# A change to a kernel

A Trainium2 kernel in raw Bass. Each change is traced through the code before it is run; then its result is given, and at the end why.

## The inputs

From the reference program:

~~~python
kernel_name = 'mk_metaformer_d2_conv_nhwc768_r4_4c4161'
~~~

The reference program's inputs, by name, type and shape:

~~~text
x: float32 [8, 16, 16, 192]
L0_conv_qkv_w: float32 [576, 192]
L0_conv_qkv_b: float32 [576]
L0_conv_proj_w: float32 [192, 192]
L0_conv_proj_b: float32 [192]
L0_conv_rel_pos_h: float32 [27, 16]
L0_conv_rel_pos_w: float32 [27, 16]
L0_ffn_in_weight: float32 [768, 192]
L0_ffn_in_bias: float32 [768]
L0_ffn_out_weight: float32 [768, 192]
L1_conv_w1: complex64 [4, 48, 48]
L1_conv_b1: complex64 [4, 48]
L1_conv_w2: complex64 [4, 48, 48]
L1_conv_b2: complex64 [4, 48]
L1_conv_Wb: float32 [192, 192]
L1_conv_bb: float32 [192]
L1_ffn_gate_w: float32 [8, 192]
L1_ffn_w1: float32 [8, 192, 768]
L1_ffn_b1: float32 [8, 768]
L1_ffn_w2: float32 [8, 768, 192]
L1_ffn_b2: float32 [8, 192]
~~~

## The kernel

This version passes the check below. Parts that the changes do not touch are left out, as marked.

~~~python
from contextlib import ExitStack
import concourse.bass as bass
from concourse import mybir
F32 = mybir.dt.float32
BF16 = mybir.dt.bfloat16
I32 = mybir.dt.int32
ALU = mybir.AluOpType
ACT = mybir.ActivationFunctionType
X = mybir.AxisListType.X
ds = bass.ds
P = 128
NIMG = 8
SIDE = 16
TOK = SIDE * SIDE
NTOK = NIMG * TOK
NT = NTOK // P
D = 192
C = 96
WS = 14
WIN = WS * WS
NH = 12
HD = 16
NPAIR = NH // 2
MAINC = WS * SIDE
EDGE = TOK - WIN
PAD0 = P
PAD1 = WIN - PAD0
KBLK = TOK + PAD1
KCOLS = PAD0 + NIMG * KBLK
HALF = 64
KROWS = HALF + 48
# ... lines 32 to 35 left out
HT = HID // P
FREQ = SIDE * (SIDE // 2 + 1)
FT = FREQ // 2
NE = 8
NTILE = 39
# ... lines 41 to 53 left out
MAX_BANKS = (0, 1, 7)
SCORE_BANKS = (2, 3, 4)
LINKS = 31
EARLY = 9
INVERT_AT = 2
TURN_AT = 6
REL_BANKS = ((0, 1, 7, 4), (5, 6, 2, 3), (4, 2, 3, 5), (6, 4, 2, 3))
# ... lines 61 to 65 left out
def metaformer(nc, a, out):
    with ExitStack() as ctx:
        def sb(name, shape, dt=F32, stack=ctx):
            return stack.enter_context(nc.sbuf_tensor(name, shape, dt))
        def sem(name):
            return ctx.enter_context(nc.semaphore(name))
        def dram(name, shape, dt=F32):
            return nc.dram_tensor(name, shape, dt, kind="Internal").ap()
        ps = ctx.enter_context(nc.psum_tensor("ps", [P, 8, 512], F32))
        q_d = [dram(f"q_d{k}", (D, NTOK), dt) for k, dt in enumerate((F32, BF16))]
        k_d = [dram(f"k_d{k}", (D, KCOLS), dt) for k, dt in enumerate((F32, BF16))]
        rel_d = [[dram(f"rel{r}_d{k}", (NH * WS, NTOK), dt) for r in "hw"] for k, dt in enumerate((F32, BF16))]
        o_d = dram("o_d", (D, NTOK))
        xs_d = dram("xs_d", (FREE + P, DX))
        x = sb("x", [P, NT, D])
        ident = sb("ident", [P, P])
        stat = sb("stat", [P, NT, 6])
        mv = sb("mv", [P, NT, 2])
        rstd = sb("rstd", [P, NT])
        spare = sb("spare", [1, 16])
        att = ExitStack()
        v_all = sb("v_all", [P, 2 * NIMG + NIMG + 1, D], stack=att)
        bv = sb("bv", [P, D], stack=att)
        vp = sb("vp", [P, 2, 2 * NIMG + NIMG + 1, 2, 32], stack=att)
        qa = sb("qa", [KROWS, 2, NTOK], stack=att)
        qb = sb("qb", [KROWS, 2, NTOK], BF16, stack=att)
        ka = sb("ka", [KROWS, 2, KCOLS], stack=att)
        kb = sb("kb", [KROWS, 2, KCOLS], BF16, stack=att)
        negm = sb("negm", [P, 2, 32], stack=att)
        nege = sb("nege", [P, 2, 8], stack=att)
        mrow = sb("mrow", [16, 2, WIN], stack=att)
        erow = sb("erow", [8, 2, P], stack=att)
# ... lines 98 to 107 stand in the diff
        rel4 = sb("rel4", [P, 2, WS, 4 * WS], stack=pre)
        rels = sb("rels", [8 * WS, 2, NTOK], stack=pre)
        xt1 = sb("xt1", [P, NIMG, 2, KBLK], stack=pre)
        wqkv = sb("wqkv", [P, WQKV], stack=pre)
        lowr = sb("lowr", [8 * WS, 2, NTOK], BF16, stack=pre)
        pre.close()
        pt = sb("pt", [98, 8, 2 * WIN], stack=att)
        pte = sb("pte", [P, 2, 2, NIMG * EDGE], stack=att)
        ot = sb("ot", [P, 2, 512], stack=att)
        ott = sb("ott", [P, 512], stack=att)
        onr = sb("onr", [P, 512], stack=att)
        rinv = sb("rinv", [P, 16], stack=att)
        att.close()
        def memory(offset, end):
            pos = [offset]
            def place(name, shape, dt=F32):
                t = nc.alloc_sbuf_tensor_at(name, shape, dt, offset=pos[0])
                size = 4
                for n in shape[1:]:
# ... lines 127 to 141 left out
        ao = up("ao", [C + 1, 2, NTOK])
# ... lines 143 to 148 left out
        idft = up("idft", [FT, 2, 2, TOK])
# ... lines 150 to 152 left out
        xnp = up("xnp", [P, 4, 4, HALF])
# ... lines 154 to 171 left out
        places = down("places", [P, NT])
# ... lines 173 to 189 left out
        add_wait = down("add_wait_i", [P, 40], I32)
        wrow = down("wrow", [P, 2])
        rows3 = down("rows3", [P, 4, DX])
        carry4 = down("carry4", [1, 1])
        xtm = down("xtm", [C, 2, 512])
        xst = down("xst", [P, 2, 2, P])
# ... lines 196 to 204 stand in the diff
                 "n_stat n_aggr n_var n_sd n_inv g_n g_t g_xt g_ps gchain g_exp g_both g_col g_rank g_run g_slot g_tab sc0 sc1 "
                 "tchain free_in res_out0 res_out1 "
                 "xs_in0 xs_in1 xs_in2 xs_in3 e_t e_xt e_wc e_h e_g e_y e_yb e_place e_wd e_w e_ys added0 added1")
        s = {n: sem(n) for n in names.split()}
        from_one = ("o_ok t_exp pv o_out res t4 f_ps "
                    "a_x a_y2 a_out e_ys").split()
        block = ctx.enter_context(nc.Block())
        def rel_done(eng, r):
            eng.wait_ge(s[("relh_ok", "relw_ok")[r % 2]], (8, 5, 16, 11)[r])
        def keys_stored(eng):
# ... lines 215 to 220 stand in the diff
        def rel_copies(eng, copy, r):
            kind = r % 2
            out_ = rels[:, kind, :].rearrange("p (b t) -> p b t", b=NIMG)
            for j in range(4):
                eng.wait_ge(s["rel_ps"], 4 * r + j + 1)
                bank = ps[0:8 * WS, REL_BANKS[r][j], :]
                if kind == 0:
                    rows = bank.rearrange("p (r x) -> p r x", r=4)
                    n = NIMG * WS
                    copy(out_[:, :, 4 * WS * j:4 * WS * (j + 1)].rearrange("p b (r w) -> p r b w", r=4),
                         rows[:, :, 0:n].rearrange("p r (b w) -> p r b w", b=NIMG), "relh_ok")
                    copy(out_[:, :, MAINC + 8 * j:MAINC + 8 * (j + 1)].rearrange("p b (r w) -> p r b w", r=4),
                         rows[:, :, n:P].rearrange("p r (b w) -> p r b w", b=NIMG), "relh_ok")
                else:
                    cols = bank.rearrange("p (r b h) -> p r b h", r=4, b=NIMG)
                    full = out_[:, :, 0:MAINC].rearrange("p b (h w) -> p w b h", w=WS)
                    if j < 3:
                        copy(full[:, 4 * j:4 * j + 4], cols, "relw_ok")
                    else:
                        copy(full[:, 12:14], cols[:, 0:2], "relw_ok")
                        copy(out_[:, :, MAINC:].rearrange("p b (h w) -> p w b h", w=2), cols[:, 2:4], "relw_ok")
        def last_rel_copies(eng, copy, r):
            kind = r % 2
            eng.wait_ge(s[f"rel_out{kind}"], 32)
            for j in range(4):
                jj, g = j // 2, j % 2
                out_ = rels[0:4 * WS, kind, g * NTOK // 2:(g + 1) * NTOK // 2].rearrange("p (b t) -> p b t", b=4)
                eng.wait_ge(s["rel_ps"], 4 * r + j + 1)
                bank = ps[0:4 * WS, REL_BANKS[r][j], :]
                if kind == 0:
                    rows = bank.rearrange("p (r x) -> p r x", r=8)
                    n = 4 * WS
                    copy(out_[:, :, 8 * WS * jj:8 * WS * (jj + 1)].rearrange("p b (r w) -> p r b w", r=8),
                         rows[:, :, 0:n].rearrange("p r (b w) -> p r b w", b=4), "relh_ok")
                    copy(out_[:, :, MAINC + 16 * jj:MAINC + 16 * (jj + 1)].rearrange("p b (r w) -> p r b w", r=8),
                         rows[:, :, n:HALF].rearrange("p r (b w) -> p r b w", b=4), "relh_ok")
                else:
                    cols = bank.rearrange("p (r b h) -> p r b h", r=8, b=4)
                    full = out_[:, :, 0:MAINC].rearrange("p b (h w) -> p w b h", w=WS)
                    if jj == 0:
                        copy(full[:, 0:8], cols, "relw_ok")
                    else:
                        copy(full[:, 8:14], cols[:, 0:6], "relw_ok")
                        copy(out_[:, :, MAINC:].rearrange("p b (h w) -> p w b h", w=2), cols[:, 6:8], "relw_ok")
        def key_cols(b):
            return PAD0 + b * KBLK
        def head(e):
            return slice(e * HALF, e * HALF + AUG)
        def gate_bank(group):
            return 6 if group == GROUPS - 1 else 0
        def rank_bank(group):
            return 7 if group == GROUPS - 1 else 5
        @block.sync
        def _(sp):
            for name in from_one:
                sp.sem_inc(s[name], 1)
# ... lines 277 to 291 stand in the diff
                sp.dma_start(k_d[low][P:D, 0:PAD0], pad[0:HALF, 1, :]).then_inc(s["kp_out"], 16)
            for i in range(NIMG):
                u = i % 2
                cols = slice(PAD0 + i * KBLK, PAD0 + (i + 1) * KBLK)
                sp.wait_ge(s["k1_low"], 2 * i + 2)
                for low, src in enumerate((kst, lowk)):
                    sp.dma_start(k_d[low][0:P, cols], src[:, u, 0, :]).then_inc(s[f"k1_out{u}"], 16)
                    sp.dma_start(k_d[low][P:D, cols], src[last_heads(i, True), u, 1, :]).then_inc(s[f"k1_out{u}"], 16)
            sp.dma_start(xs_d[FREE:, :], a["free_rows"]).then_inc(s["free_in"], 16)
            def store_rels(r):
                kind, rows = r % 2, (slice(0, 8 * WS), slice(8 * WS, 12 * WS))[r // 2]
                n = rows.stop - rows.start
                rel_done(sp, r)
                sp.dma_start(rel_d[0][kind][rows, :], rels[0:n, kind, :]).then_inc(s[f"rel_out{kind}"], 16)
                sp.wait_ge(s[f"low_ok{r}"], 1)
                sp.dma_start(rel_d[1][kind][rows, :], lowr[0:n, kind, :]).then_inc(s[f"rel_out{kind}"], 16)
            def load_pair(p, n, low, queries_keys=True, positions=True):
                Q, K = (qb, kb) if low else (qa, ka)
                for e in range(2):
                    r = e * HALF
                    sq = s[("lb" if low else "lf") + str(n)]
                    if queries_keys:
                        sp.dma_start(Q[r:r + HD, n, :], q_d[low][ds(HD * e + 2 * HD * p, HD), :]).then_inc(sq, 16)
                        sp.dma_start(K[r:r + HD, n, :], k_d[low][ds(HD * e + 2 * HD * p, HD), :]).then_inc(sq, 16)
                    if positions:
                        for kind in range(2):
                            sp.dma_start(Q[r + HD + WS * kind:r + HD + WS * (kind + 1), n, :],
                                         rel_d[low][kind][ds(WS * e + 2 * WS * p, WS), :]).then_inc(sq, 16)
            def max_rows(p, n):
                sp.wait_ge(s["m_row_ok"], 2 * p + 2)
                for e in range(2):
                    r = e * HALF + AUG - 1
                    row = qa[r:r + 1, n, :].rearrange("o (b t) -> o b t", b=NIMG)[:, :, 0:WIN]
                    sp.dma_start(row, mrow[8 * e:8 * e + 8, n, :]).then_inc(s["m_in"], 16)
                    row = qa[r:r + 1, n, :].rearrange("o (bp par t) -> o bp par t", bp=NIMG // 2, par=2)
                    sp.dma_start(row[:, :, :, WIN:],
# ... lines 328 to 336 stand in the diff
                    first = e * HALF + HD + WS * kind
                    sp.dma_start(qb[first:first + WS, 0, :], lowr[WS * e:WS * e + WS, kind, :]
                                 ).then_inc(s["lb0"], 16)
            store_rels(0)
# ... lines 341 to 348 stand in the diff
            load_pair(1, 1, 0)
            load_pair(2, 0, 1)
            for k in range(2):
                sp.wait_ge(s[f"rel_out{k}"], 64)
            def store_outputs(p, to_dram):
                sp.wait_ge(s["o_ok"], 1 + 2 * p + 2)
                for par in range(2):
                    for e in range(2):
                        r = HALF * par + 32 * e
                        src = ot[r:r + HD, :, :].rearrange("p k t -> p (k t)").rearrange("p (bp t) -> p bp t", bp=4)
                        if to_dram:
                            dst = o_d[HD * e + 2 * HD * p:HD * e + 2 * HD * p + HD, :]
                        else:
                            first = HD * e + 2 * HD * p - C
                            dst = ao[first:first + HD, 1, :]
                        dst = dst.rearrange("p (bp t) -> p bp t", bp=4)
                        sp.dma_start(dst[:, :, TOK * par:TOK * par + TOK], src).then_inc(s["o_out"], 16)
            for p in range(NPAIR - 1):
                n = p % 2
                if p > 0:
                    sp.wait_ge(s["t_ps"], 20 * p)
                    load_pair(p + 1, 1 - n, 0)
                    store_outputs(p - 1, True)
                max_rows(p + 1, 1 - n)
                if p + 3 < NPAIR:
                    sp.wait_ge(s["m_ps"], 20 * (p + 1) + 20)
                    load_pair(p + 3, 1 - n, 1)
# ... lines 376 to 379 left out
            for k in range(2):
                sp.wait_ge(s["o_ok"], 1 + 2 * (NPAIR - 1) + k + 1)
                for par in range(2):
                    for e in range(2):
                        r = HALF * par + 32 * e
                        rows = slice(C - 2 * HD + HD * e, C - HD + HD * e)
                        dst = ao[rows, 1, 4 * TOK * k:4 * TOK * (k + 1)].rearrange("p (q par t) -> p q par t", q=2, par=2)
                        sp.dma_start(dst[:, :, par, :], ot[r:r + HD, k, :].rearrange("p (q t) -> p q t", q=2)
# ... lines 388 to 391 left out
            for dst, name in ((gate, "gate"), (tri, "tri"), (rev, "rev"), (step128, "step128"),
                              (scan0, "scan0"), (first_slot, "first_slot"), (places, "places"), (add_base, "add_base")):
                sp.dma_start(dst[:], a[name]).then_inc(s["moe_in"], 16)
            sp.dma_start(ab2[:], a["ab2"].broadcast_to([FT, 4 * C])).then_inc(s["moe_in"], 16)
# ... lines 396 to 398 left out
            sp.dma_start(b2e[:].rearrange("p e d -> p (e d)"), a["b2e"].broadcast_to([P, NE * D])).then_inc(s["w3_in"], 16)
            for e in range(NE):
                sp.dma_start(xs_d[e * CAP:(e + 1) * CAP, :].rearrange("(t p) d -> p t d", p=P),
                             a["free_rows"].unsqueeze(1).broadcast_to([P, CAP // P, DX])).then_inc(s["free_in"], 16)
            sp.dma_start(out[NT], a["free_rows"][:, 0:D]).then_inc(s["res_out0"], 16)
            def store_residual(group):
                sp.wait_ge(s["res"], 1 + NT + 2 * group + 2)
# ... lines 406 to 409 left out
            def load_rows(j, b, first=None):
                if first is None:
                    first = first_slot_of(j)
                sp.dma_start(xs[:, b, :], xs_d[ds(first, P), :]).then_inc(s[f"xs_in{b}"], 16)
# ... lines 414 to 416 left out
            sp.wait_ge(s["sc0"], 16 * NT)
# ... lines 418 to 425 left out
            first = first_slot_of(EARLY)
            sp.wait_ge(s["sc1"], 16 * NT)
            sp.wait_ge(s["e_ys"], 1 + EARLY - XB + 1)
            load_rows(EARLY, EARLY % XB, first)
# ... lines 430 to 439 left out
                load_rows(j, j % XB)
        @block.gpsimd
        def _(pool):
            done = [0]
            def alone(ins):
                ins.then_inc(s["zero_ok"], 1)
# ... lines 446 to 477 stand in the diff
                        vp[0:rows, nbuf, lo:hi, :, 0:HD],
                        v_all[0:rows, lo:hi, ds(p * 32, 32)].rearrange("p k (e d) -> p k e d", e=2),
                        bv[0:rows, ds(p * 32, 32)].rearrange("p (e d) -> p e d", e=2).unsqueeze(1).broadcast_to(
                            [rows, hi - lo, 2, HD]), ALU.add
                    ).then_inc(s["v_pair"], 1)
                    pool.wait_ge(s["v_pair"], p * 2 + (1 if lo == 0 else 2))
            for r in (2, 3):
                rel_done(pool, r)
                pool.wait_ge(s["lb0"], 128)
# ... lines 487 to 489 left out
            pool.wait_ge(s["v1_ok"], 2 * NIMG)
            values(0, 0)
            values(1, 1)
            lates = [0]
            def late_op(ins):
                ins.then_inc(s["ones_ok"], 1)
# ... lines 496 to 502 stand in the diff
            late_op(nc.gpsimd.memset(xnp[:, :, :, BLK:], 1.0))
            nc.gpsimd.dma_start(wproj[0:C], a["wproj"][0:C]).then_inc(s["w2_in"], 16)
            nc.gpsimd.dma_start(wproj[C:C + 1], a["wproj"][C:C + 1]).then_inc(s["w2_in"], 16)
            for dst, name in ((wb, "wb"), (win, "win"), (wout, "wout"), (dft, "dft"), (idft, "idft"), (ab1, "ab1")):
                nc.gpsimd.dma_start(dst[:], a[name]).then_inc(s["w2_in"], 16)
# ... lines 508 to 510 left out
            late_op(nc.gpsimd.tensor_scalar(aw1[HALF:P, :, 0:BLK], aw1[HALF:P, :, 0:BLK], -1.0, None, ALU.mult))
            late_op(nc.gpsimd.tensor_scalar(aw2[HALF:CPLX, :, 0:BLK], aw2[HALF:CPLX, :, 0:BLK], -1.0, None, ALU.mult))
# ... lines 513 to 533 left out
            for j in range(NTILE):
# ... lines 535 to 540 left out
                if j >= 3:
                    first = pool.value_load(add_wait[0:1, j:j + 1], min_val=16, max_val=16 * NTILE)
                pool.wait_ge(s["e_ys"], 1 + j + 1)
                if j >= 3:
                    pool.wait_ge(s[f"added{1 - u}"], first)
# ... lines 546 to 558 left out
        def _(act):
            def copy(dst, src, done):
                nc.scalar.activation(dst, src, ACT.Copy).then_inc(s[done], 1)
# ... lines 562 to 568 left out
            def deviation(lo, hi):
                parts[0] += 1
                act.wait_ge(s["var_ok"], parts[0])
                nc.scalar.activation(rstd[:, lo:hi], rstd[:, lo:hi], ACT.Sqrt).then_inc(s["sd_ok"], 1)
            deviation(0, 4)
            def turned_image(i):
                act.wait_ge(s["t1"], i + 1)
                if i == NIMG - 1:
                    act.wait_ge(s["rel_ok"], 4)
                copy(xt1[:, i, :, 0:TOK], ps[:, i % 2, :].rearrange("p (c t) -> p c t", c=2), "xt1_ok")
            def queries(i):
                cols = slice(i * TOK, (i + 1) * TOK)
                rows = last_heads(i)
                act.wait_ge(s["q1_ps"], i + 1)
                nc.scalar.activation(qt[:, 0, cols], ps[:, 2 + 3 * (i % 2), 0:TOK], ACT.Identity, bias=bqk[:, 0:1]
                                     ).then_inc(s["q1_ok"], 1)
                act.wait_ge(s["b1_ps"], i + 1)
                nc.scalar.activation(qt[rows, 1, cols], ps[rows, 3 + 3 * (i % 2), 0:TOK], ACT.Identity,
                                     bias=bqk[rows, 1:2]).then_inc(s["q1_ok"], 1)
                act.wait_ge(s["q1_ok"], 2 * i + 2)
                copy(lowq[:, 0, cols], qt[:, 0, cols], "q1_low")
# ... lines 590 to 606 stand in the diff
            last_rel_copies(act, copy, 3)
            def exps(p, n, more):
                for tu in range(20):
                    if tu == 2 * TURN_AT and more:
                        turn_max(p + 1, 1 - n)
                    act.wait_ge(s["t_ps"], 20 * p + tu + 1)
                    if tu < 4:
                        dst, src = pte[:, tu % 2, tu // 2, :], ps[:, SCORE_BANKS[tu % 3], 0:NIMG * EDGE]
                    else:
                        dst, src = pt[:, (tu - 4) % 8, :], ps[0:98, SCORE_BANKS[tu % 3], 0:2 * WIN]
                    nc.scalar.activation(dst, src, ACT.Exp).then_inc(s["t_exp"], 1)
            def turn_max(p, n):
                act.wait_ge(s["m_turned"], p + 1)
                nc.scalar.activation(mrow[:, n, :], ps[0:16, MAX_BANKS[2], 0:WIN], ACT.Copy).then_inc(s["m_row_ok"], 1)
# ... lines 621 to 630 left out
            def turned_tokens(group):
                act.wait_ge(s["t4"], 1 + group + 1)
                for c in range(2):
                    copy(xt[:, c, :], ps[:, c, :], "xt4_ok")
            def turned_hidden(group):
                act.wait_ge(s["t4"], 1 + group + 1)
                for c in range(2):
                    copy(xh[:, c, :], ps[:, c, :], "xt4_ok")
# ... lines 639 to 727 left out
        def _(dve):
# ... lines 729 to 731 left out
            def normal(dst, t):
                return nc.vector.tensor_scalar(dst, x[:, ds(t, 1), :], mvf[:, ds(t * 2, 1)], rstd[:, ds(t, 1)],
                                               ALU.subtract, ALU.mult)
            parts, aggrs = [0], [0]
            def variances(n, lo, hi, eps):
                dve.wait_ge(s["stat_ok"], NT * (n - 1) + hi)
                for t in range(lo, hi):
                    nc.vector.bn_aggr(mv[:, t, :], stat[:, t, :]).then_inc(s["aggr_ok"], 1)
                aggrs[0] += hi - lo
                dve.wait_ge(s["aggr_ok"], aggrs[0])
                nc.vector.tensor_scalar(rstd[:, lo:hi], mv[:, lo:hi, 1], eps, None, ALU.add).then_inc(s["var_ok"], 1)
            def inv_std(lo, hi):
                parts[0] += 1
                dve.wait_ge(s["sd_ok"], parts[0])
                nc.vector.reciprocal(rstd[:, lo:hi], rstd[:, lo:hi]).then_inc(s["rstd_ok"], 1)
                dve.wait_ge(s["rstd_ok"], parts[0])
            nc.vector.memset(spare[:], 1.0).then_inc(s["spare_ok"], 1)
            def first_stats(j):
# ... lines 750 to 755 stand in the diff
            def normal_image(u, t):
                for k in range(2):
                    normal(xn1[:, u, k:k + 1, :], t + k).then_inc(s["n1"], 1)
            normal_image(0, 0)
# ... lines 760 to 765 stand in the diff
                nc.vector.tensor_copy(kpad[:, q, :], bias.broadcast_to([P, PAD0])).then_inc(s["pad_ok"], 1)
                nc.vector.tensor_copy(lowp[:, q, :], bias.broadcast_to([P, PAD0])).then_inc(s["pad_ok"], 1)
# ... lines 768 to 778 stand in the diff
                if i >= 2:
                    dve.wait_ge(s[f"k1_out{u}"], 64 * (i // 2))
                nc.vector.tensor_scalar(kst[:, u, 0, 0:TOK], ps[:, 4 + 3 * u, 0:TOK], bqk[:, 2:3], HD ** -0.5,
                                        ALU.add, ALU.mult).then_inc(s["k1_ok"], 1)
                dve.wait_ge(s["b1_ps"], i + 1)
                nc.vector.tensor_scalar(kst[rows, u, 1, 0:TOK], ps[rows, 3 + 3 * u, 0:TOK], bqk[rows, 3:4], HD ** -0.5,
                                        ALU.add, ALU.mult).then_inc(s["k1_ok"], 1)
                dve.wait_ge(s["k1_ok"], 2 * i + 2)
                nc.vector.tensor_copy(lowk[:, u, 0, 0:TOK], kst[:, u, 0, 0:TOK]).then_inc(s["k1_low"], 1)
                nc.vector.tensor_copy(lowk[rows, u, 1, 0:TOK], kst[rows, u, 1, 0:TOK]).then_inc(s["k1_low"], 1)
            for i in range(NIMG):
                if i + 2 < NIMG:
# ... lines 791 to 796 stand in the diff
            for r in range(2):
                rel_done(dve, r)
                copy(lowr[:, r, :], rels[:, r, :], f"low_ok{r}")
            def maxima(p, n, mu):
                dve.wait_ge(s["m_ps"], 20 * p + mu + 1)
                if mu < 16:
                    e, b = mu % 2, mu // 2
                    dst = negm[0:98, n, 8 * e + b:8 * e + b + 17:16]
                    src = ps[0:98, MAX_BANKS[mu % 3], 0:2 * WIN].rearrange("p (q k) -> p q k", q=2)
                else:
                    e, hb = mu % 2, (mu - 16) // 2
                    dst = nege[:, n, 4 * e + 2 * hb:4 * e + 2 * hb + 2]
                    src = ps[:, MAX_BANKS[mu % 3], :].rearrange("p (q k) -> p q k", q=2)
                nc.vector.tensor_reduce(dst, src, X, ALU.max, negate=True).then_inc(s["m_red"], 1)
            def by_block(t):
                return t.rearrange("p (b c) -> p b c", c=32)
            def sums_out(p, k, step):
# ... lines 814 to 817 left out
                elif step == 1:
                    dve.wait_ge(s["o_tr"], done + 1)
                    nc.vector.reciprocal(rinv[:], by_block(ott[:])[:, :, HD]).then_inc(s["o_rec"], 1)
                elif step == 2:
                    dve.wait_ge(s["o_rec"], done + 1)
                    nc.vector.tensor_tensor(by_block(onr[:])[:, :, 0:HD], by_block(ott[:])[:, :, 0:HD],
                                            rinv[:].unsqueeze(2).broadcast_to([P, 16, HD]), ALU.mult
# ... lines 825 to 830 left out
            def pair(p, n):
                first = p == 0
                for mu in range(MAX_AHEAD, 20):
                    step = mu - MAX_AHEAD - INVERT_AT
                    if 0 <= step < 4 and not first:
# ... lines 836 to 932 left out
            def token_rows(group):
# ... lines 934 to 936 left out
                for k in range(4):
                    nc.vector.tensor_scalar(rows[group][:, k:k + 1, 0:D], x[:, ds(group * 4 + k, 1), :], mv4[:, k, 0:1],
                                            rstd4[:, k:k + 1], ALU.subtract, ALU.mult).then_inc(s["g_n"], 1)
# ... lines 940 to 994 left out
            def table(lo, n):
# ... lines 996 to 1058 left out
            def result(j, b, u, adds, e=None):
# ... lines 1060 to 1067 left out
                nc.vector.scalar_tensor_tensor(wrow[:, 0:1], xs[:, b, D + 3:D + 4], tile["rev"][:, ds(j, 1)],
                                               xs[:, b, D + 2:D + 3], ALU.is_equal, ALU.mult).then_inc(s["e_wd"], 1)
# ... lines 1070 to 1072 left out
                nc.vector.tensor_scalar(ys[:, u, :], yb[:], wrow[:, 1:2], None, ALU.mult).then_inc(s["e_ys"], 1)
# ... lines 1074 to 1144 left out
        def _(pe):
# ... lines 1146 to 1150 left out
            def turn_image(i):
                pe.wait_ge(s["n1"], 2 * i + 2)
                if i >= 2:
                    pe.wait_ge(s["xt1_ok"], i - 1)
# ... lines 1155 to 1158 left out
                last.then_inc(s["t1"], 1)
            def halves(q):
                return slice(HALF * q, HALF * q + HALF)
            def project_image(i):
                pe.wait_ge(s["xt1_ok"], i + 1)
                if i >= 2:
                    pe.wait_ge(s["q1_ok"], 2 * (i - 1))
                    pe.wait_ge(s["k1_ok"], 2 * (i - 1))
# ... lines 1167 to 1173 left out
                mm(queries, wqkv[halves(0), HALF_QK:HALF_QK + P], xt_[halves(0), 0], start=False, stop=True
                   ).then_inc(s["q1_ps"], 1)
                mm(keys, wqkv[halves(1), HALF_QK:HALF_QK + P], xt_[halves(1), 1], start=False, stop=True
                   ).then_inc(s["k1_ps"], 1)
                mm(both, wqkv[halves(0), HALF_B + part:HALF_B + part + P], xt_[halves(0), 0], start=False, stop=True
                   ).then_inc(s["b1_ps"], 1)
            def image_values(i):
                if i >= 2:
                    pe.wait_ge(s["v1_ok"], 2 * (i - 1))
                banks = VALUE_BANKS[i % 2]
                out_ = [ps[0:98, banks[q], 0:D] for q in range(2)] + [ps[:, LAST_VALUE_BANK, 0:D]]
                cols = [slice(98 * q, 98 * q + 98) for q in range(2)] + [slice(WIN, KBLK)]
                for m, q in enumerate((0, 1, 0)):
                    if m == 2:
                        pe.wait_ge(s["v1_ok"], 2 * i)
                    mm(out_[m], xt1[:, i, 1 - q, cols[m]], wqkv[:, WV + q * D:WV + (q + 1) * D], start=True, stop=False)
                for m, q in enumerate((0, 1, 0)):
                    last = mm(out_[m], xt1[halves(q), i, q, cols[m]], wqkv[halves(q), WV + 2 * D:WV + 3 * D],
                              start=False, stop=True)
                last.then_inc(s["v1_ps"], 1)
# ... lines 1194 to 1201 left out
            pe.wait_ge(s["q1_ok"], 2 * (NIMG - 1))
            pe.wait_ge(s["k1_ok"], 2 * (NIMG - 1))
            image_values(0)
            def relative(r):
                kind = r % 2
                qi = qt[:, 0, :].rearrange("p (b t) -> p b t", b=NIMG)
                for j in range(4):
                    if (r, j) == (0, 3):
                        pe.wait_ge(s["v1_ok"], 2)
                    for q in range(4):
                        i = 4 * j + q
                        table = rel8[:, kind, i % WS, :]
                        dst = ps[0:8 * WS, REL_BANKS[r][j], q * P:(q + 1) * P]
                        if kind == 0:
# ... lines 1216 to 1225 stand in the diff
                for jj in range(2):
                    for q in range(8):
                        i = 8 * jj + q
                        for g in range(2):
                            table = rel4[halves(g), kind, i % WS, :]
                            qi = qt[halves(g), 1, g * NTOK // 2:(g + 1) * NTOK // 2].rearrange("p (b t) -> p b t", b=4)
                            dst = ps[0:4 * WS, REL_BANKS[r][2 * jj + g], q * HALF:(q + 1) * HALF]
                            if kind == 0:
                                mm(dst[:, 0:4 * WS], table, qi[:, :, WS * i:WS * i + WS], start=True, stop=True)
                                last = mm(dst[:, 4 * WS:HALF], table, qi[:, :, MAINC + 2 * i:MAINC + 2 * i + 2],
                                          start=True, stop=True)
                            elif i < WS:
                                last = mm(dst, table, qi[:, :, i:MAINC:WS], start=True, stop=True)
                            else:
                                last = mm(dst, table, qi[:, :, MAINC + i - WS:TOK:2], start=True, stop=True)
                            if q == 7:
                                last.then_inc(s["rel_ps"], 1)
            pe.wait_ge(s["rel_ok"], 4)
            pe.wait_ge(s["q1_ok"], 2 * NIMG)
            pe.wait_ge(s["k1_ok"], 2 * NIMG)
# ... lines 1246 to 1251 left out
            def max_unit(p, n, mu):
# ... lines 1253 to 1259 left out
                if mu < 16:
                    e, b = mu % 2, mu // 2
                    for q in range(2):
                        last = mm(ps[0:98, bank, q * WIN:(q + 1) * WIN],
                                  qb[head(e), n, b * TOK + 98 * q:b * TOK + 98 * q + 98],
                                  kb[head(e), n, key_cols(b):key_cols(b) + WIN], start=True, stop=True)
# ... lines 1266 to 1308 left out
            def product(p, n, w):
                pe.wait_ge(s["t_exp"], 1 + 20 * p + 4 * w + 4)
                if w == 0:
                    def edge(k, par):
                        return ps[:, 5 + k, :].rearrange("p (q t) -> p q t", q=2)[:, :, WIN:]
                    for k in range(2):
                        for par in range(2):
                            for e in range(2):
                                r = HALF * par + 32 * e
# ... lines 1318 to 1320 left out
                        for q in range(2):
                            for par in range(2):
                                for e in range(2):
                                    r = HALF * par + 32 * e
# ... lines 1325 to 1327 left out
                else:
                    for kt in range(2):
                        for par in range(2):
                            for e in range(2):
                                b = 2 * w - 2 + par
                                k, q = b // 4, b % 4 // 2
                                r = HALF * par + 32 * e
                                last = mm(ps[r:r + 32, 5 + k, q * TOK:q * TOK + WIN], vp[0:98, n, 2 * b + kt, e, :],
                                          pt[:, (2 * b + e) % 8, kt * WIN:(kt + 1) * WIN], start=(kt == 0), stop=(kt == 1))
                last.then_inc(s["pv"], 1)
            def pair(p, n):
                first = p == 0
                for j in range(10):
# ... lines 1341 to 1348 left out
                    if j == 0:
                        if not first:
# ... lines 1351 to 1353 left out
                    score_units(p, n, j)
                    for mu in mus[2:]:
                        max_unit(whose, buf, mu)
                    if j in PRODUCT_AT:
                        if PRODUCT_AT[j] == 0:
                            pe.wait_ge(s["o_tr"], 2 * p)
# ... lines 1360 to 1366 stand in the diff
                if mu in VALUES_AT:
                    image_values(VALUES_AT[mu])
                if mu in LAST_REL_AT:
                    r = LAST_REL_AT[mu]
                    if r == 2:
                        pe.wait_ge(s["v1_ok"], 12)
                    else:
                        rel_done(pe, 2)
                    last_relative(r)
            max_turn(0, 0)
            rel_done(pe, 3)
# ... lines 1378 to 1383 stand in the diff
                pair(p, p % 2)
            product(NPAIR - 1, 1, 4)
            def project(i, bank):
                for k in range(2):
                    last = two(ps[:, bank, k * D:(k + 1) * D], lambda c: ao[:, c, ds(i * TOK + k * P, P)],
                               lambda c: wproj[:, c, :])
# ... lines 1390 to 1409 left out
            def turn_hidden(src):
                for c in range(2):
                    for k in range(4):
                        last = nc.tensor.transpose(ps[:, c, k * P:(k + 1) * P], src[:, k, 64 * c:64 * c + P], ident[:])
                last.then_inc(s["t4"], 1)
            def hidden_layer(it):
# ... lines 1416 to 1428 left out
                pe.wait_ge(s["res"], 1 + NT // 2 + it * 2)
# ... lines 1430 to 1439 left out
            pe.wait_ge(s["res"], 1 + NT // 2)
# ... lines 1441 to 1472 left out
            def second_layer(it):
                pe.wait_ge(s["xt4_ok"], 2 * GROUPS + it * 2 + 2)
                pe.wait_ge(s["res"], 1 + NT + it * 2)
# ... lines 1476 to 1478 left out
                for k in range(4):
                    i, f = k // 2, k % 2
                    first = i * FREQ + f * FT
# ... lines 1482 to 1558 left out
            def first(j, u, gelus):
# ... lines 1560 to 1606 left out
def constants():
    import numpy as np
    order = window_order()
    h, w = order // SIDE, order % SIDE
    win = (w >= WS) * 1 + (h >= WS) * 2
    kconst = np.zeros((32, KCOLS), np.float32)
    def put(col, kh, kw, pens):
        kconst[kh, col] = 1
# ... lines 1615 to 1617 left out
        kconst[31, col] = 1
# ... lines 1619 to 1630 left out
    qconst = np.zeros((4, NIMG, TOK), np.float32)
    for i in range(3):
        qconst[i][:, win == i + 1] = BIG
    qconst = qconst.reshape(4, NTOK)
# ... lines 1635 to 1673 left out
def packed(w, b):
    import numpy as np
    cols = w.reshape(D, HT, P)
# ... lines 1677 to 1690 left out
def layout(v):
    import numpy as np
    order = window_order()
# ... lines 1694 to 1707 left out
    own = np.arange(P)[:, None] // HD
    own = np.concatenate([own == np.arange(8), own % 4 == np.arange(4)], 1).astype(np.float32)
    arr["rel"] = np.stack([np.concatenate([np.tile(np.concatenate(ts, 1), (8, 1)), own], 1) for ts in tabs], 1)
# ... lines 1711 to 1713 left out
    for n in range(4):
        first = HALF * (n % 2)
# ... lines 1716 to 1724 left out
    for n in range(4):
        for part in range(2):
            first = HALF * part
# ... lines 1728 to 1752 left out
~~~

## The check

Each version is built for the chip and then run in the instruction-level simulator with its race detector on. The run must end, and the outputs must be finite and agree with the reference within bounds. A version can fail by a data race, a semaphore race, a deadlock, NaN or inf, wrong values, a read of memory that it has not written, or a refusal by the build. The simulator fills memory that was never written with NaN and refuses most reads of bytes that still belong to an earlier tile. The race detector takes semaphore waits and drains, with what follows from them, as order. Queue order serves between TensorE's matmuls and transposes, except in the row-tile case below; on another engine it does not order a compute instruction's write after an earlier compute instruction's read, whatever the distance. It also counts as data races, when nothing orders them, two engines on one PSUM bank and 32-partition quadrant, reads included; two matmuls from different row tiles of one tiling mode into one bank and quadrant; and two Pool instructions in which different Q7 cores both read or both write the same 16 partitions, the cores being counted from each operand's start partition. A wait on an engine's compute instruction covers its earlier compute instructions. Most reads of SBUF or PSUM bytes last written under another tensor's name are refused, padding included.

## Change 1, to the kernel above

~~~diff
--- before.py
+++ after.py
@@ -98,10 +98,13 @@
         pre = ExitStack()
         qt = sb("qt", [P, 2, NTOK], stack=pre)
         lowq = sb("lowq", [P, 2, NTOK], BF16, stack=pre)
-        kst = sb("kst", [P, 2, 2, KBLK], stack=pre)
-        kpad = sb("kpad", [P, 2, PAD0], stack=pre)
-        lowk = sb("lowk", [P, 2, 2, KBLK], BF16, stack=pre)
-        lowp = sb("lowp", [P, 2, PAD0], BF16, stack=pre)
+        keep = ExitStack()
+        kst = sb("kst", [P, 2, 2, KBLK], stack=keep)
+        kpad = sb("kpad", [P, 2, PAD0], stack=keep)
+        lowk = sb("lowk", [P, 2, 2, KBLK], BF16, stack=keep)
+        lowp = sb("lowp", [P, 2, PAD0], BF16, stack=keep)
+        keep.close()
+        qw = sb("qw", [P, 6 * KBLK + 3 * PAD0], stack=pre)
         xn1 = sb("xn1", [P, 2, 2, D], stack=pre)
         bqk = sb("bqk", [P, 6], stack=pre)
         rel8 = sb("rel8", [P, 2, WS, 8 * WS], stack=pre)
@@ -196,9 +199,9 @@
         rows = [over_xh("rows0", [P, 4, DX])] + [ht_end(f"rows{k}", [P, 4, DX]) for k in (1, 2)] + [rows3]
         names = ("spare_ok x_in0 x_in1 x_in2 x_in3 ident_in b_in bv_in rel_in rel_ok w1_in wv_in w2_in w3_in "
                  "stat_ok aggr_ok var_ok sd_ok rstd_ok ones_ok zero_ok "
-                 "n1 t1 xt1_ok q1_ps k1_ps b1_ps v1_ps q1_ok k1_ok v1_ok k1_out0 k1_out1 q1_out kp_out "
-                 "rel_ps relh_ok relw_ok rel_out0 rel_out1 low_ok0 low_ok1 low_ok2 low_ok3 k1_low q1_low bks_ok pad_ok "
-                 "const_in lb0 lb1 lf0 lf1 v_pair "
+                 "n1 t1 xt1_ok q1_ps k1_ps b1_ps v1_ps q1_ok k1_ok v1_ok k1_out0 k1_out1 q1_out q_low_out kp_out "
+                 "rel_ps relh_ok relw_ok rel_out0 rel_out1 low_ok0 low_ok1 low_ok2 low_ok3 k1_low q1_low qw_ok bks_ok pad_ok "
+                 "const_in const_late lb0 lb1 lf0 lf1 v_pair "
                  "m_ps m_red m_turned m_row_ok m_in t_ps t_exp pv o_zero o_tr o_rec o_nrm o_ok o_out o_last0 o_last1 "
                  "ao_in p_ps res n4 t4 xt4_ok h_ps h_ok f_ps "
                  "a_x a_xf a_p1 a_y1 a_p2 a_y2 a_out moe_in xz "
@@ -215,6 +218,14 @@
             for k in range(2):
                 eng.wait_ge(s[f"k1_out{k}"], 64 * (NIMG // 2))
             eng.wait_ge(s["kp_out"], 64)
+        def spread(eng, kind):
+            for tables, n, first in ((rel8, 8, WIN), (rel4, 4, WIN + 8)):
+                shape = [P, WS, n, WS]
+                entries = xt1[:, NIMG - 1, kind, 0:WIN].rearrange("p (i k) -> p i k", i=WS)
+                own = xt1[:, NIMG - 1, kind, first:first + n]
+                eng.tensor_tensor(tables[:, kind].rearrange("p i (n k) -> p i n k", n=n),
+                                  entries.unsqueeze(2).broadcast_to(shape),
+                                  own.unsqueeze(1).unsqueeze(3).broadcast_to(shape), ALU.mult).then_inc(s["rel_ok"], 1)
         def last_heads(i, keys=False):
             first = HALF * ((i >= NIMG // 2) != keys)
             return slice(first, first + HALF)
@@ -277,15 +288,18 @@
             def tokens(j):
                 sp.dma_start(x[:, 4 * j:4 * j + 4, :], a["xp"].rearrange("t p d -> p t d")[:, 4 * j:4 * j + 4, :]
                              ).then_inc(s[f"x_in{j}"], 16)
+            sp.dma_start(xt1[:, NIMG - 1, :, 0:WIN + 12], a["rel"]).then_inc(s["rel_in"], 16)
             tokens(0)
             sp.dma_start(ident[:], a["ident"]).then_inc(s["ident_in"], 16)
             sp.dma_start(wqkv[:, 0:WV], a["wqkv"][:, 0:WV]).then_inc(s["w1_in"], 16)
             sp.dma_start(bqk[:, 0:4], a["bqk"]).then_inc(s["b_in"], 16)
-            sp.dma_start(xt1[:, NIMG - 1, :, 0:WIN + 12], a["rel"]).then_inc(s["rel_in"], 16)
             for j in range(1, 4):
                 tokens(j)
             sp.dma_start(wqkv[:, WV:], a["wqkv"][:, WV:]).then_inc(s["wv_in"], 16)
             sp.dma_start(bv[:], a["bv"].broadcast_to([P, D])).then_inc(s["bv_in"], 16)
+            for e in range(2):
+                sp.dma_start(qb[e * HALF + 44:e * HALF + 48, 0, :], a["qconst_low"].bitcast(BF16)).then_inc(s["const_in"], 16)
+                sp.dma_start(kb[e * HALF + 16:e * HALF + 48, 0, :], a["kconst_low"].bitcast(BF16)).then_inc(s["const_in"], 16)
             sp.wait_ge(s["pad_ok"], 8)
             for low, pad in enumerate((kpad, lowp)):
                 sp.dma_start(k_d[low][0:P, 0:PAD0], pad[:, 0, :]).then_inc(s["kp_out"], 16)
@@ -328,9 +342,8 @@
                                  erow[4 * e:4 * e + 4, n, :].rearrange("p (par t) -> p par t", par=2)[:, :, 4:]
                                  ).then_inc(s["m_in"], 16)
             keys_stored(sp)
-            sp.wait_ge(s["q1_out"], 16 * 2 * NIMG)
+            sp.wait_ge(s["q_low_out"], 16 * NIMG)
             load_pair(0, 0, 1, positions=False)
-            load_pair(0, 0, 0, positions=False)
             for kind in range(2):
                 sp.wait_ge(s[f"low_ok{kind}"], 1)
                 for e in range(2):
@@ -341,8 +354,10 @@
             store_rels(1)
             for k in range(2):
                 sp.wait_ge(s[f"rel_out{k}"], 32)
+            sp.wait_ge(s["q1_out"], 48)
+            load_pair(0, 0, 0)
             load_pair(1, 1, 1)
-            load_pair(0, 0, 0, queries_keys=False)
+            sp.wait_ge(s["const_late"], 192)
             max_rows(0, 0)
             store_rels(2)
             store_rels(3)
@@ -446,32 +461,29 @@
                 done[0] += 1
                 pool.wait_ge(s["zero_ok"], done[0])
             alone(nc.gpsimd.memset(xt1[:, :, :, TOK:], 0.0))
+            pool.wait_ge(s["rel_in"], 16)
+            spread(nc.gpsimd, 1)
+            pool.wait_ge(s["rstd_ok"], 2)
             alone(nc.gpsimd.memset(v_all[:, 3 * NIMG, :], 0.0))
             alone(nc.gpsimd.memset(vp[:, :, :, :, HD:], 1.0))
-            pool.wait_ge(s["rel_in"], 16)
-            for kind in range(2):
-                for tables, n, first in ((rel8, 8, WIN), (rel4, 4, WIN + 8)):
-                    shape = [P, WS, n, WS]
-                    entries = xt1[:, NIMG - 1, kind, 0:WIN].rearrange("p (i k) -> p i k", i=WS)
-                    own = xt1[:, NIMG - 1, kind, first:first + n]
-                    nc.gpsimd.tensor_tensor(tables[:, kind].rearrange("p i (n k) -> p i n k", n=n),
-                                            entries.unsqueeze(2).broadcast_to(shape),
-                                            own.unsqueeze(1).unsqueeze(3).broadcast_to(shape), ALU.mult
-                                            ).then_inc(s["rel_ok"], 1)
-            for n in range(2):
-                for e in range(2):
-                    nc.gpsimd.dma_start(qa[e * HALF + 44:e * HALF + 48, n, :], a["qconst"]).then_inc(s["const_in"], 16)
-                    nc.gpsimd.dma_start(ka[e * HALF + 16:e * HALF + 48, n, :], a["kconst"]).then_inc(s["const_in"], 16)
-                    nc.gpsimd.dma_start(qb[e * HALF + 44:e * HALF + 48, n, :], a["qconst_low"].bitcast(BF16)
-                                        ).then_inc(s["const_in"], 16)
-                    nc.gpsimd.dma_start(kb[e * HALF + 16:e * HALF + 48, n, :], a["kconst_low"].bitcast(BF16)
-                                        ).then_inc(s["const_in"], 16)
             for i in range(0, NIMG, 2):
                 cols = slice(i * TOK, (i + 2) * TOK)
                 pool.wait_ge(s["q1_low"], 2 * i + 4)
-                for low, src in enumerate((qt, lowq)):
-                    nc.gpsimd.dma_start(q_d[low][0:P, cols], src[:, 0, cols]).then_inc(s["q1_out"], 16)
-                    nc.gpsimd.dma_start(q_d[low][P:D, cols], src[last_heads(i), 1, cols]).then_inc(s["q1_out"], 16)
+                nc.gpsimd.dma_start(q_d[1][0:P, cols], lowq[:, 0, cols]).then_inc(s["q_low_out"], 16)
+                nc.gpsimd.dma_start(q_d[1][P:D, cols], lowq[last_heads(i), 1, cols]).then_inc(s["q_low_out"], 16)
+            nc.gpsimd.dma_start(q_d[0][0:P, :], qt[:, 0, :]).then_inc(s["q1_out"], 16)
+            for i in (0, NIMG // 2):
+                cols = slice(i * TOK, (i + NIMG // 2) * TOK)
+                nc.gpsimd.dma_start(q_d[0][P:D, cols], qt[last_heads(i), 1, cols]).then_inc(s["q1_out"], 16)
+            for n in range(2):
+                for e in range(2):
+                    nc.gpsimd.dma_start(qa[e * HALF + 44:e * HALF + 48, n, :], a["qconst"]).then_inc(s["const_late"], 16)
+                    nc.gpsimd.dma_start(ka[e * HALF + 16:e * HALF + 48, n, :], a["kconst"]).then_inc(s["const_late"], 16)
+                    if n == 0:
+                        nc.gpsimd.dma_start(qb[e * HALF + 44:e * HALF + 48, 1, :], a["qconst_low"].bitcast(BF16)
+                                            ).then_inc(s["const_late"], 16)
+                        nc.gpsimd.dma_start(kb[e * HALF + 16:e * HALF + 48, 1, :], a["kconst_low"].bitcast(BF16)
+                                            ).then_inc(s["const_late"], 16)
             def values(p, nbuf):
                 for lo, hi, rows in ((0, 2 * NIMG, 98), (2 * NIMG, 3 * NIMG + 1, P)):
                     nc.gpsimd.tensor_tensor(
@@ -496,7 +508,8 @@
                 lates[0] += 1
                 pool.wait_ge(s["ones_ok"], lates[0])
             keys_stored(pool)
-            pool.wait_ge(s["q1_out"], 16 * 2 * NIMG)
+            pool.wait_ge(s["q_low_out"], 16 * NIMG)
+            pool.wait_ge(s["q1_out"], 48)
             for k in range(2):
                 pool.wait_ge(s[f"rel_out{k}"], 64)
             late_op(nc.gpsimd.memset(ao[C:C + 1, :, :], 1.0))
@@ -590,17 +603,24 @@
                 copy(lowq[rows, 1, cols], qt[rows, 1, cols], "q1_low")
             act.wait_ge(s["b_in"], 16)
             turned_image(0)
-            deviation(4, NT)
+            deviation(4, 8)
             for i in range(NIMG):
                 if i + 1 < NIMG:
                     turned_image(i + 1)
                 queries(i)
+                if i == 0:
+                    deviation(8, NT)
             def image_values(i):
                 a_, b_ = VALUE_BANKS[i % 2]
                 act.wait_ge(s["v1_ps"], i + 1)
                 copy(v_all[:, 2 * NIMG + i, :], ps[:, LAST_VALUE_BANK, 0:D], "v1_ok")
                 copy(v_all[0:98, 2 * i:2 * i + 2, :], ps[0:98, a_:b_ + 1, 0:D], "v1_ok")
             image_values(0)
+            keys_stored(act)
+            by_rows = qt[:, 0, :].rearrange("p (b t) -> p b t", b=NIMG)
+            by_cols = qw[:, 0:NTOK].rearrange("p (b w h) -> p b w h", b=NIMG, w=SIDE)
+            copy(by_cols[:, :, 0:WS, :], by_rows[:, :, 0:MAINC].rearrange("p b (h w) -> p b w h", w=WS), "qw_ok")
+            copy(by_cols[:, :, WS:, :], by_rows[:, :, MAINC:].rearrange("p b (h w) -> p b w h", w=2), "qw_ok")
             rel_copies(act, copy, 1)
             for i in range(1, 6):
                 image_values(i)
@@ -750,6 +770,8 @@
                 dve.wait_ge(s[f"x_in{j}"], 16)
                 for t in range(4 * j, 4 * j + 4):
                     stats(t)
+            dve.wait_ge(s["rel_in"], 16)
+            spread(nc.vector, 0)
             first_stats(0)
             variances(1, 0, 4, 1e-6)
             inv_std(0, 4)
@@ -760,6 +782,8 @@
             dve.wait_ge(s["b_in"], 16)
             nc.vector.tensor_scalar(bqk[:, 4:6], bqk[:, 2:4], HD ** -0.5, None, ALU.mult).then_inc(s["bks_ok"], 1)
             normal_image(1, 2)
+            first_stats(1)
+            variances(1, 4, 8, 1e-6)
             dve.wait_ge(s["bks_ok"], 1)
             for q in range(2):
                 bias = bqk[:, 4 + q:5 + q]
@@ -768,11 +792,8 @@
                 for dst in (kst, lowk):
                     nc.vector.tensor_copy(dst[:, :, q, TOK:], bias.unsqueeze(2).broadcast_to([P, 2, PAD1])
                                           ).then_inc(s["pad_ok"], 1)
+            inv_std(4, 8)
             dve.wait_ge(s["pad_ok"], 8)
-            for j in range(1, 4):
-                first_stats(j)
-            variances(1, 4, NT, 1e-6)
-            inv_std(4, NT)
             def keys(i, u):
                 rows = last_heads(i, True)
                 dve.wait_ge(s["k1_ps"], i + 1)
@@ -791,6 +812,11 @@
                     dve.wait_ge(s["t1"], i + 1)
                     normal_image(i % 2, 2 * i + 4)
                 keys(i, i % 2)
+                if i == 0:
+                    for j in range(2, 4):
+                        first_stats(j)
+                    variances(1, 8, NT, 1e-6)
+                    inv_std(8, NT)
             def copy(dst, src, done):
                 nc.vector.tensor_copy(dst, src).then_inc(s[done], 1)
             rel_copies(dve, copy, 0)
@@ -1216,10 +1242,11 @@
                             mm(dst[:, 0:NIMG * WS], table, qi[:, :, WS * i:WS * i + WS], start=True, stop=True)
                             last = mm(dst[:, NIMG * WS:P], table, qi[:, :, MAINC + 2 * i:MAINC + 2 * i + 2],
                                       start=True, stop=True)
-                        elif i < WS:
-                            last = mm(dst, table, qi[:, :, i:MAINC:WS], start=True, stop=True)
                         else:
-                            last = mm(dst, table, qi[:, :, MAINC + i - WS:TOK:2], start=True, stop=True)
+                            if i == 0:
+                                pe.wait_ge(s["qw_ok"], 2)
+                            last = mm(dst, table, qw[:, 0:NTOK].rearrange("p (b w h) -> p b w h", b=NIMG, w=SIDE)[:, :, i, :],
+                                      start=True, stop=True)
                     last.then_inc(s["rel_ps"], 1)
             def last_relative(r):
                 kind = r % 2
@@ -1360,7 +1387,7 @@
                             pe.wait_ge(s["v_pair"], 2 * p + 2)
                         product(p, n, PRODUCT_AT[j])
             rel_done(pe, 0)
-            pe.wait_ge(s["const_in"], 16 * 16)
+            pe.wait_ge(s["const_in"], 64)
             pe.wait_ge(s["lb0"], 128)
             for mu in range(20):
                 max_unit(0, 0, mu)
@@ -1378,6 +1405,7 @@
             for i in (6, 7):
                 image_values(i)
             pe.wait_ge(s["lb1"], 128)
+            pe.wait_ge(s["const_late"], 192)
             for mu in range(MAX_AHEAD):
                 max_unit(1, 1, mu)
             for p in range(NPAIR):
~~~

### Trace

1. Hunks in diff order.
- Allocation: kst, kpad, lowk and lowp go on a stack `keep`, closed at once. `qw` [P, 6*KBLK+3*PAD0] takes their bytes.
- Names: adds q_low_out, qw_ok, const_late.
- Helper `spread(eng, kind)`: writes rel8 and rel4, reads xt1[:, 7], increments rel_ok.
- SP head: the "rel" load comes first; qb and kb constants for n=0 go on SP, counted in const_in.
- SP middle: waits q_low_out, later q1_out 48, then one full load_pair(0,0,0); const_late 192 before max_rows.
- Pool: spread kind 1, wait rstd_ok 2, two memsets, q stores split, remaining constants on const_late; later waits changed.
- ACT: deviation in three parts; keys_stored, two copies into qw.
- DVE: spread kind 0, stats in three parts.
- PE: relative() kind 1 reads qw; const_in 64, const_late 192.

2. Space under `qw`. KBLK = 256+68 = 324. Old set: kst 16*324 = 5184, kpad 1024, lowk 8*324 = 2592, lowp 512, sum 9312 bytes. qw: (1944+384)*4 = 9312. Equal, so xn1 and everything behind it keep their addresses.

3. Does ACT overwrite kst or lowk while still in use? ACT runs `keys_stored(act)` first: k1_out0 and k1_out1 at 256, kp_out at 64. Each image posts 4 DMAs = 64, four images per u = 256; the pads post 4*16 = 64. All are final values. The DMAs start after k1_low >= 2*i+2, at i=7 16, which follows DVE's reads of kst for lowk. The pad writes lie behind pad_ok 8. Every reader and writer of the old tensors is therefore ordered before the first write of qw.

4. Is each qw byte that PE reads written under that name? View p b w h, 8*16*16 = 2048 = NTOK. The first copy fills w 0..13 from columns 0..223 of each image (h stride 14, w stride 1), the second w 14..15 from 224..255 (h stride 2). PE reads `[:, :, i, :]`, i = 0..15. For i=3 the old moving operand was columns 3, 17, 31, …; the new one is w=3, h=0..15, the same values. For i=14 the old one was 224, 226, …; same again. N = 8*16 = 128 matches dst. Each AP has at most three free dimensions. ACT's read of its own qt is behind `act.wait_ge(s["q1_ok"], 2 * i + 2)`, 16 at i=7. PE waits qw_ok 2 of 2 before the first use.

5. Can the ACT wait on keys_stored close a cycle? It needs SP's key stores, which need DVE keys(7), which need PE project_image(7) and ACT queries up to 5; all precede it. ACT's image_values(0) stands before it, so PE's v1_ok 2 in relative(0) is met. DVE's rel_copies(0) needs only relative(0). SP's wait low_ok1 comes after the key stores were issued. No cycle.

6. Later tenants of the qw bytes. From qt: pt 12544, pte 7680, ot 4096, ott 2048, onr 2048, rinv 64, end 28480; qt+lowq end at 24576, so ott, onr and rinv reach into qw. Their DVE writes follow PE's max_unit(0, 0, mu) or its products of pair 0, both later than relative(1) on PE. Pool's late memsets and loads wait rel_out0/1 64, and rel_out1 follows the copies of relative(1). Ordered.

7. qt is now read later by q_d[0] DMAs; does pt overwrite it? SP waits q1_out 48 before load_pair(0,0,0), whose lf0 increments feed the scores. The lf0 wait is left out, but lf0 still gets 8*16 = 128 as before (4+4, now 8). ACT's exp waits t_ps, after the scores. Pool's later memsets also wait q1_out 48 and q_low_out 128. That closes if the unseen wait is what it was.

8. Counts and contents of the q stores. q_low_out: i = 0,2,4,6, two each, 128 = 16*NIMG. q1_out: 1 + 2 DMAs = 48. For i=0 last_heads is 0:64, columns 0:1024; for i=4, 64:128, 1024:2048; each block is wholly one half. They are issued after q1_low 16, when all qt parts are written. DMA completion is awaited at full totals, as the Trainium skill's DMA page demands ("why a DMA increments its semaphore by 16").

9. Constants. const_in: 2 e * 2 = 4 DMAs = 64, tensors qb, kb n=0. const_late: qa and ka, 2*2*2 = 8, plus qb and kb n=1, 4: 12*16 = 192. PE's max_unit(0,0) reads qb/kb n=0 behind const_in 64 and lb0 128; max_unit(1,1) is behind lb1 and const_late 192, and pair(0), which reads qa/ka, comes later still. Does max_rows clash with the constant row? Row r+AUG-1 of qa may lie in 44..47; `sp.wait_ge(s["const_late"], 192)` stands before max_rows(0,0). load_pair rows 0..43 are disjoint. The SP loads are bf16 to bf16, so the HWDGE no-cast rule is kept.

10. spread on two engines. rel_ok gets 2 from DVE and 2 from Pool; the printed waits ask 4, the total, so no partial mix can satisfy them. Both read xt1[:, 7, kind, 0:208] after rel_in 16; Pool's memset touches 256 and up. ACT overwrites xt1[7] only after rel_ok 4. DVE operands start at partition 0, so the different-quadrant hang does not arise; fp32, three free dimensions [14, n, 14] as on Pool.

11. Statistics chain. stat_ok thresholds 4, 8, 16 match the stats issued (4, +4, +8). aggr_ok 4, 8, 16; var_ok, sd_ok, rstd_ok 1, 2, 3; ACT's deviation parts 1, 2, 3. DVE i=0 normalises tiles 4,5, i=1 tiles 6,7, behind inv_std(4,8); i=2 tile 8 is behind inv_std(8,16), run after keys(0). Cycle? inv_std(8) needs ACT after turned_image(1) and queries(0): t1 2 needs n1 4 (already given), q1_ps 1 comes from project_image(0), whose k1_ps and b1_ps DVE has already consumed in keys(0). inv_std(4,8) needs ACT after turned_image(0), t1 1, n1 2. Closed. bn_aggr outputs read by normal are behind the aggr_ok wait.

12. Pool's `rstd_ok` 2 wait: DVE and ACT reach it without Pool in the printed lines. Whether some left-out line on PE or ACT waits zero_ok 3 early cannot be seen; the printed memset of the xt1 pad remains first. vp and v_all[24] are written before values(0,0), with zero_ok waited in `alone`. bks_ok still precedes the pad copies, and pad_ok 8 still precedes keys.

13. Weighing. No printed line leaves a buffer unordered or a count unmet. The riskiest new access is ACT's write of qw over kst/lowk, closed by `keys_stored(act)`; next is the late q_d[0] store from qt, closed by the q1_out 48 waits. What remains is hidden zero_ok, rstd_ok or lf0 thresholds. The forecast is a pass.

Verdict before the run: it passes the check (chance of passing: 87 in 100).

### Result

The version passed the check. It also gave the right result on a Trainium2 chip.

## Why change 1 passed

A near version failed with a data race:

~~~text
RaceCondition: Single-core race (core 0)
WRITE(qa) without proper synchronization with prior op WRITE(qa) that updates const_late to 16, but this WRITE only waited on const_late >= 0. Both are SDMA packets (numbered per (queue, engine) ring, over the whole run, in the order their producers registered them): prior is packets on SWDGE queue 0 (qPoolDynamic) engines 0,1,2,3 (#11 on engine 0); current is packets on HWDGE queue of SP (qSPDynamicHW) engines 0,1,2,3,4,5,6,7 (#79 on engine 0): different DMA queues, and nothing but a waited semaphore orders packets across queues. Remedy: wait the earlier DMA's semaphore before issuing the lat [cut]
[cut]
~~~

From that version to this one:

~~~diff
--- before.py
+++ after.py
@@ -358,4 +358,5 @@
             load_pair(0, 0, 0)
             load_pair(1, 1, 1)
+            sp.wait_ge(s["const_late"], 192)
             max_rows(0, 0)
             store_rels(2)
@@ -619,6 +620,5 @@
             by_rows = qt[:, 0, :].rearrange("p (b t) -> p b t", b=NIMG)
             by_cols = qw[:, 0:NTOK].rearrange("p (b w h) -> p b w h", b=NIMG, w=SIDE)
-            for b in range(NIMG):
-                copy(by_cols[:, b, 0:WS, :], by_rows[:, b, 0:MAINC].rearrange("p (h w) -> p w h", w=WS), "qw_ok")
+            copy(by_cols[:, :, 0:WS, :], by_rows[:, :, 0:MAINC].rearrange("p b (h w) -> p b w h", w=WS), "qw_ok")
             copy(by_cols[:, :, WS:, :], by_rows[:, :, MAINC:].rearrange("p b (h w) -> p b w h", w=2), "qw_ok")
             rel_copies(act, copy, 1)
@@ -1245,5 +1245,5 @@
                         else:
                             if i == 0:
-                                pe.wait_ge(s["qw_ok"], NIMG + 1)
+                                pe.wait_ge(s["qw_ok"], 2)
                             last = mm(dst, table, qw[:, 0:NTOK].rearrange("p (b w h) -> p b w h", b=NIMG, w=SIDE)[:, :, i, :],
                                       start=True, stop=True)
~~~

The easiest place to break is row `r = e * HALF + AUG - 1` of `qa`. Pool's DMA writes `qa[e * HALF + 44:e * HALF + 48, n, :]` from `qconst`; SP's `max_rows` then writes the maxima into a row of `qa`.

Before the change, all 16 constant DMAs counted in `const_in`. PE waited for 256 before `max_unit(0, 0, mu)`, and SP's `m_row_ok` wait followed from those units, so the constants had landed.

Now PE's first wait is `const_in` 64, covering only `qb` and `kb` for n=0. PE's `const_late` wait comes after `max_turn(0, 0)`, so it orders nothing before `max_rows(0, 0)`. SP's `sp.wait_ge(s["const_late"], 192)` does: 8 + 4 = 12 DMAs of 16.

The near version lacks that line. Its message names two `qa` writes: the prior brings `const_late` to 16 on SWDGE engines 0 to 3, matching the first four-row `qconst` load. The SP write on engines 0 to 7 is likely the `mrow` DMA, whose slowest dimension is 8. The rule, from the message and the DMA skill page, is that the queues do not order DMAs with each other; here a waited completion semaphore does. The other differing lines split a copy and raise its count to match; the message does not concern them.

The trace in hindsight. The forecast was right. Step 9 decided it: it asked whether `max_rows` clashes with the constant rows and closed that with SP's wait of 192, the very line the near version lacks. Step 13 ranked other accesses as riskiest, though the near run failed at the one in step 9. Step 6 rested partly on the left-out write of `ott`, step 7 on the left-out `lf0` wait, step 9 on the unprinted value of `AUG`, and step 12 on left-out waits. The pass settles, for the simulator, the doubts about `zero_ok`, `rstd_ok` and `lf0`; the chip run shows a right result there but does not test the order.

To carry over. When one DMA semaphore is split so that an early consumer waits for fewer loads, find each later writer or reader that was ordered only through that consumer. Check that its issuing engine now waits the new semaphore's full total before it, or waits on something that follows such a wait on another engine.
